# Narrower L/X slot block, a shared one-hot buffer, and a reordered finish across Pool, PE, ACT and DVE

A Trainium2 kernel in raw Bass, reviewed for correctness before it was run.

## The reference

~~~python
import numpy as np
import jax
import jax.numpy as jnp
def _softmax(x, axis=-1):
    return jax.nn.softmax(x, axis=axis)
def _gelu(x):
    return jax.nn.gelu(x, approximate=True)
def _silu(x):
    return jax.nn.silu(x)
def _sigmoid(x):
    return jax.nn.sigmoid(x)
def _layernorm(x, axis=-1, eps=1e-05):
    m = jnp.mean(x, axis=axis, keepdims=True)
    v = jnp.var(x, axis=axis, keepdims=True)
    return (x - m) / jnp.sqrt(v + eps)
def _scatter_add(tgt, idx, src, axis=0):
    return tgt.at[idx].add(src)
def _segment_sum(src, seg, n):
    return jax.ops.segment_sum(src, seg, n)
kernel_name = 'mk_adj_seq_d1_adj_r2_9e42ae'
def setup_inputs(seed: int=0):
    np.random.seed(seed)
    _w = jnp.asarray
    def _rec_inputs():
        import jax
        import jax.numpy as jnp
        _gk = jax.random.key(seed)
        x = -0.003407 + 1.001 * jax.random.normal(jax.random.fold_in(_gk, 1), (2048, 128), jnp.float32)
        _a = jax.random.bernoulli(jax.random.fold_in(_gk, 2), 0.00195312, (2048, 2048))
        adj = _a.astype(jnp.int32)
        return (x, adj)
    x, adj = _rec_inputs()
    def _L0_gnn_setup():
        import jax, jax.numpy as jnp
        import numpy as np
        LAYER_IDX = 2
        T = 5
        K = 2
        EXP_DILATION = False
        QUANTILES = (0.25, 0.5, 0.75)
        SELF_RATIO = 0.5
        USE_SELF = True
        RESIDUAL = True
        key = jax.random.key(seed)
        kx, ka, kw = jax.random.split(key, 3)
        N, D = (512, 128)
        x = jax.random.normal(kx, (N, D), dtype=jnp.float32)
        A = (jax.random.uniform(ka, (N, N)) < 0.05).astype(jnp.int32)
        W = jax.random.normal(kw, (D, D), dtype=jnp.float32) / np.sqrt(D).astype(np.float32)
        b = jnp.zeros((D,), dtype=jnp.float32)
        return {'x': x, 'A': A, 'W': W, 'b': b}
    _L0_gnn_all = _L0_gnn_setup()
    _L0_gnn_in = {k: v for k, v in _L0_gnn_all.items() if k in ('W', 'b')}
    del _L0_gnn_all
    return {'x': x, 'adj': adj, 'L0_gnn_W': _L0_gnn_in['W'], 'L0_gnn_b': _L0_gnn_in['b']}
def reference(x, adj, L0_gnn_W, L0_gnn_b):
    import jax
    import jax.numpy as jnp
    def _L0_gnn_ref(x, A, W, b):
        import jax, jax.numpy as jnp
        import numpy as np
        LAYER_IDX = 2
        T = 5
        K = 2
        EXP_DILATION = False
        QUANTILES = (0.25, 0.5, 0.75)
        SELF_RATIO = 0.5
        USE_SELF = True
        RESIDUAL = True
        N, D = x.shape
        mask = A != 0
        rank = jnp.cumsum(mask.astype(jnp.int32), axis=1) - 1
        num_nbr = mask.sum(axis=1)
        m_i = jnp.where(num_nbr > T, jnp.ceil(num_nbr / K).astype(jnp.int32), jnp.int32(1))
        skip = m_i * (2 ** (LAYER_IDX - 1) if EXP_DILATION else 1)
        remove = mask & ((rank + 1) % skip[:, None] == 0)
        keep = mask & ~remove
        n_keep = keep.sum(axis=1)
        big = jnp.finfo(x.dtype).max
        vals = jnp.where(keep[:, :, None], x[None, :, :], big)
        svals = jnp.sort(vals, axis=1)
        w_q = jnp.asarray(1.0 / len(QUANTILES), x.dtype)
        agg = jnp.zeros((N, D), x.dtype)
        for q in QUANTILES:
            idx = jnp.maximum(jnp.ceil(q * n_keep).astype(jnp.int32) - 1, 0)
            picked = jnp.take_along_axis(svals, idx[:, None, None], axis=1)[:, 0, :]
            agg = agg + w_q * picked
        agg = jnp.where((n_keep > 0)[:, None], agg, jnp.zeros((), x.dtype))
        if USE_SELF:
            agg = (1.0 - SELF_RATIO) * agg + SELF_RATIO * x
        out = agg @ W.T + b
        if RESIDUAL:
            out = out + x
        return out
    x = _L0_gnn_ref(x, adj, L0_gnn_W, L0_gnn_b)
    return x
_drawn_inputs = setup_inputs
def setup_inputs(seed=0):
    import zlib
    import numpy as np
    out = dict(_drawn_inputs(seed))
    spreads = {'L0_gnn_b': (0.0, 0.1)}
    factors = {}
    for name, (base, spread) in spreads.items():
        noise = np.random.default_rng([zlib.crc32(name.encode()), seed]).standard_normal(out[name].shape)
        drawn = base * np.exp(spread * noise) if base else spread * noise
        out[name] = jnp.asarray(drawn.astype(out[name].dtype))
    for name, factor in factors.items():
        out[name] = (out[name] * factor).astype(out[name].dtype)
    return out
~~~

## The kernel before

This version passed the check below.

Parts that the change does not touch are left out, as marked.

~~~python
from contextlib import ExitStack
import numpy as np
import concourse.bass as bass
from concourse import mybir
F32 = mybir.dt.float32
F16 = mybir.dt.float16
BF16 = mybir.dt.bfloat16
I32 = mybir.dt.int32
U32 = mybir.dt.uint32
ALU = mybir.AluOpType
ACT = mybir.ActivationFunctionType
AX = mybir.AxisListType
P = 128
N = 2048
D = 128
NT = N // P
BITS = 4
GROUPS = N // BITS
QUARTERS = 4
GQ = GROUPS // QUARTERS
WORDS = 8 * QUARTERS
BIG = float(np.finfo(np.float32).max)
THIRD = float(np.float32(1.0 / 3.0))
MAGIC = float(3 << 22)
S, M, L, X = range(4)
LEAST, MOST = (6, 7, 9, 13), (6, 8, 12, 16)
M_RANKS = (0, 1, 2, 4, 5, 6)
S_RANKS = (0, 1, 3, 4)
MR, SR = len(M_RANKS), len(S_RANKS)
SIDE = 7
class Phase:
    def __init__(self, lo, hi, xcap):
        self.lo, self.hi, self.tiles = lo, hi, hi - lo
        self.caps = (P, P, LSLOTS - xcap, xcap)
        self.lcap = LSLOTS - xcap
LSLOTS = P // 2
BLOCKS = 3
G_M, G_S = SIDE, SIDE + MR
NG = SIDE + MR + SR
PHASES = (Phase(0, NT // 2, 4), Phase(NT // 2, NT, 4))
OFFS = lambda ph: (2 * P, P, 0, ph.lcap)
ACT_TILES = (9, 11, 13)
FIELDS = 2 * WORDS + 3
MASKS = 4
RING = 8
H_DIAG, H_ID, H_TRI, H_ONES, H_GRP, H_TP, H_SLOT = np.cumsum([0, 4 * P, P, P, P, GROUPS, 2 * NT]).tolist()
H_END = H_SLOT + BLOCKS * P
C_ID, C_LEAST, C_MOST, C_LO, C_HI, C_V, C_CAP = np.cumsum([0, P, 4, 4, 4, 4, SIDE + 1]).tolist()
C_END = C_CAP + 16
def constants():
    h = np.zeros((P, H_END), np.float16)
    eye = np.eye(P)
    for b in range(BITS):
# ... lines 54 to 76 left out
def build(nc, x, adj, w, b, hconst, cconst, out):
    ctx = ExitStack()
    with ctx:
        def sb(name, shape, dt):
            return ctx.enter_context(nc.sbuf_tensor(name, shape, dt))
        def pb(name, shape, dt):
            return ctx.enter_context(nc.psum_tensor(name, shape, dt))
        def sem(name):
            return ctx.enter_context(nc.semaphore(name))
        A = sb("A", [P, RING, N], I32)
# ... lines 87 to 101 left out
        onerow = sb("onerow", [1, P], F32)
        codes = sb("codes", [P, NT, WORDS], I32)
        part = sb("part", [P, NT, 2, WORDS], I32)
        rec = sb("rec", [P, NT, FIELDS], F16)
        cnt = sb("cnt", [P, NT], F32)
        full = sb("full", [P, NT], F32)
        ok = sb("ok", [P, NT], F32)
        placed = sb("placed", [P, NT], F32)
        slot = sb("slot", [P, NT], F32)
        fb = sb("fb", [P, NT], F16)
        class Bufs:
            def __init__(self, f, ph):
                def own(name, shape, dt):
                    return sb(f"{name}{f}", shape, dt)
                nb = BLOCKS
                self.ge = own("ge", [P, 4, ph.tiles], F32)
                self.le = own("le", [P, 4, ph.tiles], F32)
                self.cls = own("cls", [P, 4, ph.tiles], F16)
                self.fits = own("fits", [P, 4, ph.tiles], F32)
                self.at = own("at", [P, 4, ph.tiles], F32)
                self.hot = own("hot", [P, 2, nb * P], F16)
                self.R = own("R", [P, nb, FIELDS], F32)
                self.rid = own("rid", [P, nb], F32)
                self.none = own("none", [P, nb], F32)
                self.rown = own("rown", [P, nb], I32)
                self.bits = own("bits", [P, nb, WORDS], I32)
                self.bit = own("bit", [P, BITS, nb, WORDS], I32)
                self.keys = own("keys", [P, nb, BITS, WORDS], F32)
                self.keyr = own("keyr", [P, BITS * WORDS], F32)
                self.top = own("top", [P, nb + 1, 8], F32)
                self.eq = own("eq", [P, 4], F32)
                self.em = own("em", [P, 4], F32)
                self.lv = own("lv", [P, 8], F32)
                self.lk = own("lk", [P, 4, 8], F32)
                self.lkv = own("lkv", [P, 8], F32)
                self.nbL = own("nbL", [P, 8], I32)
                self.nb = own("nb", [P, nb - 1, 8], I32)
                self.G = own("G", [P, NG, D], F32)
                self.diagw = own("diagw", [LSLOTS, 4, LSLOTS], F16)
                self.Lraw = own("Lraw", [P, SIDE, P], F32)
                self.small = own("small", [P, LSLOTS, 8], F32)
                xcap = LSLOTS - ph.lcap
                self.xpos = own("xpos", [P, xcap, 2 * SIDE], F32)
                self.large = own("large", [P, xcap, 8], F32)
                self.sums = own("sums", [P, 2, LSLOTS], F32)
                self.sumt = own("sumt", [P, 2, LSLOTS], F32)
                self.agg = own("agg", [P, 2, D], F32)
                self.s_part = sem(f"s_part{f}")
                self.s_rec = sem(f"s_rec{f}")
                self.s_cls = sem(f"s_cls{f}")
                self.s_bef = sem(f"s_bef{f}")
                self.s_hot = sem(f"s_hot{f}")
                self.s_put = sem(f"s_put{f}")
                self.s_R = sem(f"s_R{f}")
                self.s_nbL = sem(f"s_nbL{f}")
                self.s_nb = sem(f"s_nb{f}")
                self.s_row = sem(f"s_row{f}")
                self.s_fill = sem(f"s_fill{f}")
                self.s_g = [sem(f"s_g{f}_{g}") for g in range(NG)]
                self.s_dw = sem(f"s_dw{f}")
                self.s_lw = sem(f"s_lw{f}")
                self.s_lt = sem(f"s_lt{f}")
                self.s_lraw = sem(f"s_lraw{f}")
                self.s_agg = [sem(f"s_agg{f}_{k}") for k in range(2)]
                self.s_aggL = sem(f"s_aggL{f}")
        B = [Bufs(f, ph) for f, ph in enumerate(PHASES)]
        scr = sb("scr", [P, 12, D], F32)
        m3 = sb("m3", [P, 4, D], F32)
        s4 = sb("s4", [P, 6, D], F32)
        ENDS = ((0, 2), (0, 1), (None, 0), (1, 1), (1, 2))
        ends = range(len(ENDS))
        aggT = sb("aggT", [P, len(ENDS), P], F32)
        endrow = sb("endrow", [P, len(ENDS)], I32)
        own = sb("own", [P, len(ENDS), D], F32)
        y = sb("y", [P, len(ENDS), D], F32)
        fbn = sb("fbn", [P, 1], I32)
        fbnf = sb("fbnf", [P, 1], F32)
# ... lines 179 to 193 left out
        rowlist = nc.dram_tensor("rowlist", (N, 1), I32, kind="Internal").ap()
        ps_code = pb("ps_code", [P, 2, GROUPS], F32)
        ps_misc = pb("ps_misc", [P, 512], F32)
        ps_rec = pb("ps_rec", [P, 512], F32)
        ps_t = pb("ps_t", [P, 2, 512], F32)
        ps_o = pb("ps_o", [P, 2, 512], F32)
        fbcount = ps_misc[:, 64:64 + NT]
        fbfront = ps_misc[:, 96:96 + NT]
        fout = ps_misc[0:1, 128:128 + D]
        finish = [ps_o[:, 0, 0:D], ps_code[:, 0, 0:D], ps_code[:, 1, 0:D], ps_rec[:, 0:D]]
        def before(ph):
            return ps_misc[:, 0:4 * ph.tiles].rearrange("p (c t) -> p c t", c=4)
        def lweight():
            return ps_misc[:, 256:256 + 4 * LSLOTS].rearrange("p (h r) -> p h r", h=4)
        recs = ps_rec[:, 0:BLOCKS * FIELDS].rearrange("p (k f) -> p k f", k=BLOCKS)
        s_adj = [sem(f"s_adj{t}") for t in range(NT)]
        s_h = sem("s_h")
        s_c = sem("s_c")
        s_w = sem("s_w")
        s_b = sem("s_b")
# ... lines 214 to 232 left out
        s_bo = sem("s_bo")
        s_bc = sem("s_bc")
        s_bst = sem("s_bst")
        s_y = sem("s_y")
        s_yc = sem("s_yc")
        s_one = sem("s_one")
        s_fb = sem("s_fb")
        s_fbc = sem("s_fbc")
        s_fbn = sem("s_fbn")
        s_fpre = sem("s_fpre")
        s_fat = sem("s_fat")
        s_list = sem("s_list")
        s_fa = sem("s_fa")
# ... lines 246 to 250 left out
        def made(t):
            return sum((i in ACT_TILES) == (t in ACT_TILES) for i in range(t + 1))
        def mask_made(engine, t):
            engine.wait_ge(s_amask if t in ACT_TILES else s_mask, made(t))
        def counted(engine, tiles):
            theirs = sum(t in ACT_TILES for t in range(tiles))
            engine.wait_ge(s_cnt[0], tiles - theirs)
            if theirs:
                engine.wait_ge(s_cnt[1], theirs)
        block = ctx.enter_context(nc.Block())
        @block.sync
        def _(sp):
            for t in range(NT):
# ... lines 264 to 266 left out
                if t == 0:
                    sp.dma_start(hc[:], hconst).then_inc(s_h, 16)
                if t == 1:
                    sp.dma_start(cc[:], cconst).then_inc(s_c, 16)
                    sp.dma_start(wsb[:], w).then_inc(s_w, 16)
                    sp.dma_start(brow[:], b).then_inc(s_b, 16)
# ... lines 273 to 277 left out
            sp.wait_ge(s_bst, 64)
            sp.wait_ge(s_fbn, 1)
            sp.wait_ge(s_sc, 16 * len(ENDS))
            n = sp.value_load(fbn[0:1, 0:1], min_val=0, max_val=N)
            with sp.If(n > 0):
# ... lines 283 to 285 left out
                with sp.Fori(0, n) as i:
# ... lines 287 to 291 left out
                    sp.sem_inc(s_fs, 1)
        @block.gpsimd
        def _(pool):
            for u in B:
                nc.gpsimd.memset(u.G[:, 0:SIDE, :], BIG).then_inc(u.s_fill, 1)
                nc.gpsimd.memset(u.G[:, SIDE:, :], 0.0).then_inc(u.s_fill, 1)
            nc.gpsimd.memset(own[:], 0.0).then_inc(B[1].s_fill, 1)
            def gather(to, source, index, done):
                nc.gpsimd.indirect_dma_start(
                    to, None, source[:, :], bass.IndirectOffsetOnAxis(ap=index.bitcast(U32), axis=0),
                    bounds_check=N - 1, oob_is_err=False).then_inc(done, 16)
            def gather_own(e):
                gather(own[:, e, :], out, endrow[:, e:e + 1], s_own[e])
            for f, u in enumerate(B):
                pool.wait_ge(u.s_fill, 2 + f)
                pool.wait_ge(u.s_nbL, 1)
                for j in range(SIDE):
                    gather(u.G[:, j, :], x, u.nbL[:, j:j + 1], u.s_g[j])
                pool.wait_ge(u.s_nb, 1)
                orders = [[(G_M + j, 0, r) for j, r in enumerate(M_RANKS)],
                          [(G_S + j, 1, r) for j, r in enumerate(S_RANKS)]]
                for g, k, r in sum(orders[::-1] if f == 0 else orders, []):
                    gather(u.G[:, g, :], x, u.nb[:, k, r:r + 1], u.s_g[g])
            pool.wait_ge(B[1].s_fill, 3)
            pool.wait_ge(s_bst, 64)
            pool.wait_ge(s_endrow, 2)
            for e in ends:
                gather_own(e)
            for e in ends:
                pool.wait_ge(s_own[e], 16)
            for e in ends:
                pool.wait_ge(s_yc, e + 1)
                nc.gpsimd.indirect_dma_start(
                    out[:, :], bass.IndirectOffsetOnAxis(ap=endrow[:, e:e + 1].bitcast(U32), axis=0),
                    y[:, e, :], None, bounds_check=N - 1, oob_is_err=False).then_inc(s_sc, 16)
            pool.wait_ge(s_sc, 16 * len(ENDS))
            pool.wait_ge(s_fbn, 1)
            n = pool.value_load(fbn[0:1, 0:1], min_val=0, max_val=N)
            with pool.If(n > 0):
                pool.wait_ge(s_fat, 1)
                for t in range(NT):
                    nc.gpsimd.indirect_dma_start(
                        rowlist[:, :], bass.IndirectOffsetOnAxis(ap=fbat[:, t:t + 1].bitcast(U32), axis=0),
                        fbrow[:, t:t + 1], None, bounds_check=N - 1, oob_is_err=False).then_inc(s_list, 16)
        @block.scalar
        def _(act):
            copy = nc.scalar.copy
            def record(f):
# ... lines 340 to 347 left out
                act.wait_ge(u.s_part, 1)
                copy(rec[:, r, 0:2 * WORDS], part[:, r].rearrange("p t a w -> p t (a w)")).then_inc(u.s_rec, 1)
            def compacted(f):
                ph, u = PHASES[f], B[f]
                act.wait_ge(u.s_put, ph.tiles)
                copy(u.bits[:], recs[:, :, WORDS:2 * WORDS]).then_inc(u.s_R, 1)
                copy(u.R[:], recs).then_inc(u.s_R, 1)
            def base_rows(g):
                act.wait_ge(s_bt, g + 1)
                copy(xT[:, g * 512:(g + 1) * 512], ps_o[:, 1, :]).then_inc(s_btc, 1)
                act.wait_ge(s_bo, g + 1)
                copy(base[:, 4 * g:4 * g + 4, :].rearrange("p k d -> p (k d)"), ps_o[:, 0, :]).then_inc(s_bc, 1)
            def block0(f):
                u = B[f]
                for c, k in enumerate((4, SIDE - 4)):
                    act.wait_ge(u.s_lt, c + 1)
                    nc.scalar.activation(u.Lraw[:, 4 * c:4 * c + k, :].rearrange("p j q -> p (j q)"),
                                         ps_t[:, c, 0:k * P], ACT.Copy, scale=-THIRD / 2).then_inc(u.s_lraw, 1)
            def make_mask(t):
                act.wait_ge(s_adj[t], 16)
                if t >= MASKS:
                    act.wait_ge(s_code, t - MASKS + 1)
                    act.wait_ge(s_cnt[(t - MASKS) in ACT_TILES], made(t - MASKS))
                m = mask[:, t % MASKS, :]
# ... lines 372 to 377 left out
            for t in range(NT):
# ... lines 379 to 387 left out
                if t == 2:
                    act.wait_ge(s_wt, 1)
                    copy(wT[:], ps_t[:, 0, 0:D]).then_inc(s_wc, 1)
                if t == PHASES[0].hi - 1:
                    record(0)
# ... lines 393 to 399 left out
            for e in ends:
                if ENDS[e][1] == 0:
                    block0(1)
                else:
                    act.wait_ge(s_at, sum(ENDS[i][1] > 0 for i in range(e + 1)))
                    nc.scalar.activation(aggT[:, e, :], ps_o[:, 1, 0:P], ACT.Copy, scale=THIRD / 2).then_inc(s_ac, 1)
        @block.tensor
        def _(pe):
            ident = cc[:, C_ID:C_ID + P]
            pe.wait_ge(s_h, 16)
            def compact(f):
                ph, u = PHASES[f], B[f]
                pe.wait_ge(u.s_cls, 1)
                pe.matmul(before(ph), hc[:, H_TRI:H_TRI + P], u.cls[:], start=True, stop=False)
                for t in range(ph.tiles - 1):
                    last = pe.matmul(before(ph)[:, :, t + 1:], hc[:, H_ONES:H_ONES + P],
                                     u.cls[:, :, t:t + 1].to_broadcast([P, 4, ph.tiles - 1 - t]),
                                     start=False, stop=(t == ph.tiles - 2))
                last.then_inc(u.s_bef, 1)
                pe.wait_ge(u.s_rec, 1)
                if f:
                    pe.wait_ge(B[f - 1].s_R, 2)
                for t in range(ph.tiles):
                    pe.wait_ge(u.s_hot, t + 1)
                    for k in range(BLOCKS):
                        last = pe.matmul(recs[:, k, :], u.hot[:, t % 2, k * P:(k + 1) * P],
                                         rec[:, ph.lo + t, :], start=(t == 0 and k == 0),
                                         stop=(t == ph.tiles - 1), skip_group_check=True)
                    last.then_inc(u.s_put, 1)
            def base_rows(g):
                if g == 0:
                    pe.wait_ge(s_x, 16)
                    pe.wait_ge(s_wti, 1)
                    pe.wait_ge(s_bp, 1)
                for k in range(4):
                    last = pe.transpose(ps_o[:, 1, k * P:(k + 1) * P], xs[:, 4 * g + k, :], ident)
                last.then_inc(s_bt, 1)
                if g:
                    pe.wait_ge(s_bc, g)
                for i in range(3):
                    pe.matmul(ps_o[:, 0, :], oneb[:], bparts[:, i].rearrange("p k d -> p (k d)"),
                              start=(i == 0), stop=False, skip_group_check=True)
                pe.wait_ge(s_btc, g + 1)
                for k in range(4):
                    last = pe.matmul(ps_o[:, 0, k * D:(k + 1) * D], xT[:, (4 * g + k) * P:(4 * g + k + 1) * P],
                                     wTi[:], start=False, stop=True, skip_group_check=True)
                last.then_inc(s_bo, 1)
            def block0(f):
                u = B[f]
                pe.wait_ge(u.s_dw, 1)
                if f:
                    pe.wait_ge(B[0].s_aggL, 1)
                    pe.wait_ge(B[0].s_lraw, 2)
                pe.matmul(lweight(), hc[0:LSLOTS, H_ONES:H_ONES + P], u.diagw[:],
                          start=True, stop=True).then_inc(u.s_lw, 1)
                for j in range(SIDE):
                    pe.wait_ge(u.s_g[j], 16)
                    last = pe.transpose(ps_t[:, j // 4, (j % 4) * P:(j % 4 + 1) * P], u.G[:, j, :], ident)
                    if j in (3, SIDE - 1):
                        last.then_inc(u.s_lt, 1)
            for t in range(NT):
                mask_made(pe, t)
                if t >= 2:
                    pe.wait_ge(s_word, t - 1)
                for q in range(BITS):
                    pe.matmul(ps_code[:, t % 2, :], hc[:, H_DIAG + q * P:H_DIAG + (q + 1) * P],
                              mask[:, t % MASKS, q * GROUPS:(q + 1) * GROUPS], start=(q == 0), stop=False)
                pe.matmul(ps_code[:, t % 2, :], hc[:, H_ID:H_ID + P], hc[:, H_GRP:H_GRP + GROUPS],
                          start=False, stop=True).then_inc(s_code, 1)
                if t == 1:
                    pe.wait_ge(s_c, 16)
                    pe.wait_ge(s_w, 16)
                    pe.transpose(ps_t[:, 0, 0:D], wsb[:], ident).then_inc(s_wt, 1)
                if t == PHASES[0].hi:
                    compact(0)
            compact(1)
            block0(0)
            for g in range(4):
                base_rows(g)
            pe.wait_ge(s_fb, 1)
            pe.wait_ge(B[0].s_aggL, 1)
            pe.matmul(fbcount, hc[:, H_ONES:H_ONES + P], fb[:], start=True, stop=True).then_inc(s_fbc, 1)
            pe.wait_ge(s_fbn, 1)
            pe.wait_ge(s_bc, 4)
            pe.wait_ge(s_word, NT)
            pe.wait_ge(B[1].s_R, 2)
            n = 0
            for e in ends:
                f, k = ENDS[e]
                if k == 0:
                    block0(1)
                    pe.wait_ge(B[1].s_aggL, 1)
                else:
                    pe.wait_ge(B[f].s_agg[k - 1], 1)
                    if n:
                        pe.wait_ge(s_ac, n)
                    n += 1
                    pe.transpose(ps_o[:, 1, 0:P], B[f].agg[:, k - 1, :], ident).then_inc(s_at, 1)
                    pe.wait_ge(s_ac, n)
                if e >= len(finish):
                    pe.wait_ge(s_yc, e + 1 - len(finish))
                pe.matmul(finish[e % len(finish)], aggT[:, e, :], wT[:], start=True, stop=True).then_inc(s_y, 1)
            n = pe.value_load(fbn[0:1, 0:1], min_val=0, max_val=N)
            with pe.If(n > 0):
                pe.matmul(fbfront, hc[:, H_TRI:H_TRI + P], fb[:], start=True, stop=False)
                for t in range(NT - 1):
                    last = pe.matmul(fbfront[:, t + 1:NT], hc[:, H_ONES:H_ONES + P],
                                     fb[:, t:t + 1].to_broadcast([P, NT - 1 - t]), start=False, stop=(t == NT - 2))
                last.then_inc(s_fpre, 1)
                with pe.Fori(0, n) as i:
                    pe.wait_ge(s_fc, i + 1)
                    pe.matmul(fout, fcol[:], wT[:], start=True, stop=False)
                    pe.matmul(fout, fxcol[:], wTi[:], start=False, stop=False)
                    pe.matmul(fout, onerow[:, 0:1], brow[:], start=False, stop=True).then_inc(s_fp, 1)
        @block.vector
        def _(dve):
            V = nc.vector
            steps = [0]
            def step(instruction):
                steps[0] += 1
                return instruction.then_inc(s_v, 1)
            def settle():
                dve.wait_ge(s_v, steps[0])
            def network(layers, start, pool, final):
                place, free = dict(start), list(pool)
                uses = {}
# ... lines 526 to 543 left out
            def make_mask(t):
                dve.wait_ge(s_adj[t], 16)
                if t >= MASKS:
                    dve.wait_ge(s_code, t - MASKS + 1)
                    dve.wait_ge(s_cnt[(t - MASKS) in ACT_TILES], made(t - MASKS))
                V.tensor_scalar(mask[:, t % MASKS, :], A[:, t % RING, :], 0.0, None, ALU.not_equal).then_inc(s_mask, 1)
            def search(t):
                dve.wait_ge(s_code, t + 1)
                for q in range(QUARTERS):
                    last = V.max(codes[:, t, 8 * q:8 * q + 8], ps_code[:, t % 2, q * GQ:(q + 1) * GQ])
                last.then_inc(s_word, 1)
            def neighbours(f, meanwhile):
                ph, u = PHASES[f], B[f]
                r = slice(ph.lo, ph.hi)
                wide = [P, 4, ph.tiles]
                def const(at):
                    return cc[:, at:at + 4].unsqueeze(2).to_broadcast(wide)
                dve.wait_ge(s_word, ph.hi)
# ... lines 562 to 570 left out
                step(V.tensor_scalar(ok[:, r], full[:, r], float(GROUPS), None, ALU.is_lt))
                step(V.tensor_tensor(u.ge[:], u.ge[:], u.le[:], ALU.mult))
                settle()
                V.tensor_tensor(u.cls[:], u.ge[:], ok[:, r].unsqueeze(1).to_broadcast(wide), ALU.mult).then_inc(u.s_cls, 1)
                meanwhile(0)
                dve.wait_ge(u.s_cls, 1)
                dve.wait_ge(u.s_bef, 1)
                step(V.tensor_tensor(u.le[:], before(ph), const(C_CAP + 8 * f), ALU.is_lt))
                step(V.tensor_tensor(u.at[:], before(ph), const(C_CAP + 8 * f + 4), ALU.add))
                settle()
                step(V.tensor_tensor(u.fits[:], u.le[:], u.cls[:], ALU.mult))
                settle()
                step(V.tensor_tensor(u.at[:], u.at[:], u.fits[:], ALU.mult))
                settle()
                step(V.tensor_reduce(slot[:, r], u.at[:].rearrange("p c t -> p t c"), AX.X, ALU.add))
                settle()
                for t in range(ph.tiles):
                    if t >= 2:
                        dve.wait_ge(u.s_put, t - 1)
                    V.tensor_scalar(u.hot[:, t % 2, :], hc[:, H_SLOT:H_END],
                                    slot[:, ph.lo + t:ph.lo + t + 1], None, ALU.is_equal).then_inc(u.s_hot, 1)
                step(V.tensor_reduce(placed[:, r], u.fits[:].rearrange("p c t -> p t c"), AX.X, ALU.add))
                settle()
                last = V.scalar_tensor_tensor(fb[:, r], cnt[:, r], float(LEAST[0]), placed[:, r], ALU.is_ge, ALU.subtract)
                if f == len(PHASES) - 1:
                    last.then_inc(s_fb, 1)
                def decode(blocks):
                    for q in range(BITS):
                        step(V.tensor_scalar(u.bit[:, q, blocks], u.bits[:, blocks], q, 1,
                                             ALU.logical_shift_right, ALU.bitwise_and))
                    settle()
                    dve.wait_ge(u.s_R, 2)
                    for q in range(BITS):
                        step(V.scalar_tensor_tensor(u.keys[:, blocks, q, :], u.R[:, blocks, 0:WORDS],
                                                    float(1 + GROUPS * (BITS - 1 - q)), u.bit[:, q, blocks],
                                                    ALU.add, ALU.mult))
                meanwhile(1)
                dve.wait_ge(u.s_R, 1)
                decode(slice(0, 1))
                n_slot = u.R[:, 0, 2 * WORDS + 2:2 * WORDS + 3]
                step(V.tensor_scalar(u.eq[:], cc[:, C_LO:C_LO + 4], n_slot, None, ALU.is_equal))
                step(V.tensor_scalar(u.lv[:], cc[:, C_V:C_V + 8], n_slot, None, ALU.is_le))
                settle()
                step(V.scalar_tensor_tensor(u.em[:], cc[:, C_HI:C_HI + 4], n_slot, u.eq[:], ALU.is_equal, ALU.add))
                flat = u.keys[:].rearrange("p k b w -> p k (b w)")
                step(V.max(u.top[:, 0, :], flat[:, 0, :]))
                settle()
                step(V.match_replace(u.keyr[:], u.top[:, 0, :], flat[:, 0, :], 0.0))
                settle()
                step(V.max(u.top[:, 1, :], u.keyr[:]))
                settle()
                tl = u.top[:, 0:2, :].rearrange("p a b -> p (a b)")
                h = LSLOTS
                step(V.tensor_scalar(u.lk[h:P, 0, :], tl[h:P, 5:13], u.em[h:P, 0:1], None, ALU.mult))
                step(V.tensor_tensor(u.lkv[0:h, :], tl[0:h, 0:8], u.lv[0:h, :], ALU.mult))
                for i in range(1, 4):
                    settle()
                    step(V.scalar_tensor_tensor(u.lk[h:P, i, :], tl[h:P, 5 + i:13 + i], u.em[h:P, i:i + 1],
                                                u.lk[h:P, i - 1, :], ALU.mult, ALU.add))
                settle()
                step(V.tensor_tensor(u.lkv[h:P, :], u.lk[h:P, 3, :], u.lv[h:P, :], ALU.mult))
                settle()
                V.tensor_scalar(u.nbL[:], u.lkv[:], -1.0, float(N), ALU.mult, ALU.add).then_inc(u.s_nbL, 1)
                decode(slice(1, BLOCKS))
                settle()
                for k in range(1, BLOCKS):
                    step(V.max(u.top[:, 1 + k, :], flat[:, k, :]))
                settle()
                V.tensor_scalar(u.nb[:], u.top[:, 2:, :], -1.0, float(N), ALU.mult, ALU.add).then_inc(u.s_nb, 1)
                step(V.scalar_tensor_tensor(u.rid[:], u.R[:, :, 2 * WORDS], float(P), u.R[:, :, 2 * WORDS + 1],
                                            ALU.mult, ALU.add))
                step(V.tensor_scalar(u.none[:], u.R[:, :, 2 * WORDS + 2], 0.0, float(2 * N), ALU.is_equal, ALU.mult))
                settle()
                step(V.tensor_tensor(u.rown[:], u.rid[:], u.none[:], ALU.add))
                settle()
                side = slice(f * LSLOTS, (f + 1) * LSLOTS)
                V.tensor_copy(endrow[side, 2:3], u.rown[side, 0:1])
                for e, (g, k) in enumerate(ENDS):
                    if g == f:
                        last = V.tensor_copy(endrow[:, e:e + 1], u.rown[:, k:k + 1])
                last.then_inc(s_endrow, 1)
                for i in range(4):
                    last = V.tensor_scalar(u.diagw[:, i, :], hc[0:h, H_ID:H_ID + h], u.em[0:h, i:i + 1], None, ALU.mult)
                last.then_inc(u.s_dw, 1)
            def classes_lx(f):
                ph, u = PHASES[f], B[f]
                n, lc = LSLOTS, ph.lcap
                dve.wait_ge(u.s_lraw, 2)
                raw = u.Lraw[:].rearrange("p j (c r) -> p r j c", c=2)
                for i in range(n):
                    step(V.max(u.small[:, i, :], raw[:, i]))
                for i in range(n - lc):
                    step(V.tensor_scalar(u.xpos[:, i, :].rearrange("p (j c) -> p j c", c=2), raw[:, lc + i], -1.0,
                                         None, ALU.mult))
                settle()
                for i in range(n - lc):
                    step(V.max(u.large[:, i, :], u.xpos[:, i, :]))
                settle()
                def rank(k, xs):
                    return u.small[:, lc:n, k] if xs else u.small[:, 0:lc, k]
                def rank_from_top(k):
                    return u.large[:, :, 2 * SIDE - 1 - k]
                for i, (a, b, xs) in enumerate(((1, 3, 0), (2, 4, 0), (2, 5, 1), (3, 6, 1))):
                    o = u.sumt[:, i % 2, lc:n] if xs else u.sumt[:, i % 2, 0:lc]
                    step(V.tensor_tensor(o, rank(a, xs), rank(b, xs), ALU.add))
                settle()
                step(V.tensor_tensor(u.sums[:, 0, 0:lc], u.sumt[:, 0, 0:lc], rank(5, 0), ALU.add))
                step(V.tensor_tensor(u.sums[:, 1, 0:lc], u.sumt[:, 1, 0:lc], rank(7, 0), ALU.add))
                step(V.tensor_tensor(u.sums[:, 0, lc:n], u.sumt[:, 0, lc:n], rank_from_top(8), ALU.subtract))
                step(V.tensor_tensor(u.sums[:, 1, lc:n], u.sumt[:, 1, lc:n], rank_from_top(10), ALU.subtract))
                settle()
                dve.wait_ge(u.s_lw, 1)
                lw = lweight()
                step(V.tensor_tensor(u.sumt[:, :, 0:lc], lw[:, 0:2, 0:lc], u.sums[:, :, 0:lc], ALU.mult))
                step(V.tensor_tensor(u.sumt[:, :, lc:n], lw[:, 2:4, lc:n], u.sums[:, :, lc:n], ALU.mult))
                settle()
                V.scalar_tensor_tensor(aggT[:, 2, f * n:(f + 1) * n], u.sumt[:, 0, :], -1.0, u.sumt[:, 1, :], ALU.mult,
                                       ALU.subtract).then_inc(u.s_aggL, 1)
            def class_s(f):
                u = B[f]
                for g in range(G_S, NG):
                    dve.wait_ge(u.s_g[g], 16)
                g0, g1, g2, g3 = [u.G[:, g, :] for g in range(G_S, NG)]
                v = [s4[:, i] for i in range(6)]
                step(V.tensor_tensor(v[0], g0, g1, ALU.min))
                step(V.tensor_tensor(v[1], g0, g1, ALU.max))
                step(V.tensor_tensor(v[2], g2, g3, ALU.min))
                step(V.tensor_tensor(v[3], g2, g3, ALU.max))
                settle()
                step(V.tensor_tensor(v[4], v[1], v[3], ALU.min))
# ... lines 701 to 703 left out
                dve.wait_ge(u.s_agg[1], 1)
            def class_m(f):
                u = B[f]
                for g in range(G_M, G_S):
                    dve.wait_ge(u.s_g[g], 16)
                network([[(0, 5), (1, 3), (2, 4)], [(1, 2), (3, 4)], [(0, 3), (2, 5)], [(0, 1), (2, 3), (4, 5)],
                         [(1, 2), (3, 4)]],
# ... lines 711 to 715 left out
                dve.wait_ge(u.s_agg[0], 1)
            def end(e):
                dve.wait_ge(s_y, e + 1)
                dve.wait_ge(s_own[e], 16)
                V.tensor_tensor(y[:, e, :], finish[e % len(finish)], own[:, e, :], ALU.add).then_inc(s_yc, 1)
            def tile(t):
                if t + 2 < NT and t + 2 not in ACT_TILES:
# ... lines 723 to 726 left out
            for t in range(PHASES[0].hi):
# ... lines 728 to 730 left out
                dve.wait_ge(s_wc, 1)
                V.scalar_tensor_tensor(wTi[:], wT[:], 0.5, cc[:, C_ID:C_ID + P], ALU.mult, ALU.add).then_inc(s_wti, 1)
                dve.wait_ge(s_b, 16)
                for k in range(4):
# ... lines 735 to 742 left out
                    left = bleft[:, i]
                V.tensor_copy(bparts[:, 2], left).then_inc(s_bp, 1)
            neighbours(0, lambda k: tile(PHASES[0].hi + k))
            for t in range(PHASES[0].hi + 2, NT):
                tile(t)
            neighbours(1, lambda k: None)
            classes_lx(0)
            dve.wait_ge(s_fbc, 1)
            step(V.tensor_reduce(fbnf[:], fbcount, AX.X, ALU.add))
            settle()
            V.tensor_copy(fbn[:], fbnf[:]).then_inc(s_fbn, 1)
            class_s(0)
            class_m(0)
            end(0)
            end(1)
            classes_lx(1)
            class_m(1)
            end(2)
            class_s(1)
            end(3)
            end(4)
            dve.wait_ge(s_fbn, 1)
            n = dve.value_load(fbn[0:1, 0:1], min_val=0, max_val=N)
            with dve.If(n > 0):
                is_nb, rnk = A[:, 1, :].bitcast(F32), A[:, 2, :].bitcast(F32)
                kept, vals, below = A[:, 3, :], A[:, 4, :].bitcast(F32), A[:, 5, :].bitcast(F32)
                ones = A[:, 6, :].bitcast(F32)
                V.memset(ones, 1.0)
                tp = hc[:, H_TP:H_SLOT].rearrange("p (t a) -> p t a", a=2)
                dve.wait_ge(s_fpre, 1)
                V.tensor_scalar(fbpos[:], fb[:], -2.0 * N, 2.0 * N, ALU.mult, ALU.add)
                dve.drain()
                V.tensor_tensor(fbat[:], fbpos[:], fbfront, ALU.add)
                V.scalar_tensor_tensor(fbrow[:], tp[:, :, 0], float(P), tp[:, :, 1], ALU.mult, ALU.add).then_inc(s_fat, 1)
                dve.wait_ge(s_list, 16 * NT)
                with dve.Fori(0, n) as i:
# ... lines 779 to 829 left out
def kernel(x, adj, L0_gnn_W, L0_gnn_b):
# ... lines 831 to 842 left out
    args = [nc.dram_tensor(k, a.shape, mybir.dt.from_np(a.dtype), kind="ExternalInput").ap()
            for k, a in arrays.items()]
    out = nc.dram_tensor("out_dram", (N, D), F32, kind="ExternalOutput").ap()
# ... lines 846 to 848 left out
~~~

## The change

The L and X classes now use 40 slots per phase instead of 64, which shrinks the per-slot sorting, the evacuation of `ps_t` and the weight matmul. The unused columns of `aggT` are zeroed once by the Pool engine. One shared `hot` buffer with a slot per tile replaces two two-deep ones, so DVE no longer waits for PE tile by tile. The mixed L/X end moves to last place, with the second phase's gathers, neighbour decoding and DVE class work reordered to match, and the fallback count moves behind the second end.

~~~diff
--- before.py
+++ after.py
@@ -30,11 +30,12 @@
 SIDE = 7
 class Phase:
     def __init__(self, lo, hi, xcap):
         self.lo, self.hi, self.tiles = lo, hi, hi - lo
-        self.caps = (P, P, LSLOTS - xcap, xcap)
-        self.lcap = LSLOTS - xcap
+        self.caps = (P, P, LUSED - xcap, xcap)
+        self.lcap = LUSED - xcap
 LSLOTS = P // 2
+LUSED = 40
 BLOCKS = 3
 G_M, G_S = SIDE, SIDE + MR
 NG = SIDE + MR + SR
 PHASES = (Phase(0, NT // 2, 4), Phase(NT // 2, NT, 4))
@@ -108,8 +109,9 @@
         ok = sb("ok", [P, NT], F32)
         placed = sb("placed", [P, NT], F32)
         slot = sb("slot", [P, NT], F32)
         fb = sb("fb", [P, NT], F16)
+        hot = sb("hot", [P, max(ph.tiles for ph in PHASES), BLOCKS * P], F16)
         class Bufs:
             def __init__(self, f, ph):
                 def own(name, shape, dt):
                     return sb(f"{name}{f}", shape, dt)
@@ -118,9 +120,8 @@
                 self.le = own("le", [P, 4, ph.tiles], F32)
                 self.cls = own("cls", [P, 4, ph.tiles], F16)
                 self.fits = own("fits", [P, 4, ph.tiles], F32)
                 self.at = own("at", [P, 4, ph.tiles], F32)
-                self.hot = own("hot", [P, 2, nb * P], F16)
                 self.R = own("R", [P, nb, FIELDS], F32)
                 self.rid = own("rid", [P, nb], F32)
                 self.none = own("none", [P, nb], F32)
                 self.rown = own("rown", [P, nb], I32)
@@ -136,16 +137,16 @@
                 self.lkv = own("lkv", [P, 8], F32)
                 self.nbL = own("nbL", [P, 8], I32)
                 self.nb = own("nb", [P, nb - 1, 8], I32)
                 self.G = own("G", [P, NG, D], F32)
-                self.diagw = own("diagw", [LSLOTS, 4, LSLOTS], F16)
-                self.Lraw = own("Lraw", [P, SIDE, P], F32)
-                self.small = own("small", [P, LSLOTS, 8], F32)
-                xcap = LSLOTS - ph.lcap
+                self.diagw = own("diagw", [LSLOTS, 4, LUSED], F16)
+                self.Lraw = own("Lraw", [P, SIDE, 2, LUSED], F32)
+                self.small = own("small", [P, LUSED, 8], F32)
+                xcap = LUSED - ph.lcap
                 self.xpos = own("xpos", [P, xcap, 2 * SIDE], F32)
                 self.large = own("large", [P, xcap, 8], F32)
-                self.sums = own("sums", [P, 2, LSLOTS], F32)
-                self.sumt = own("sumt", [P, 2, LSLOTS], F32)
+                self.sums = own("sums", [P, 2, LUSED], F32)
+                self.sumt = own("sumt", [P, 2, LUSED], F32)
                 self.agg = own("agg", [P, 2, D], F32)
                 self.s_part = sem(f"s_part{f}")
                 self.s_rec = sem(f"s_rec{f}")
                 self.s_cls = sem(f"s_cls{f}")
@@ -167,9 +168,9 @@
         B = [Bufs(f, ph) for f, ph in enumerate(PHASES)]
         scr = sb("scr", [P, 12, D], F32)
         m3 = sb("m3", [P, 4, D], F32)
         s4 = sb("s4", [P, 6, D], F32)
-        ENDS = ((0, 2), (0, 1), (None, 0), (1, 1), (1, 2))
+        ENDS = ((0, 2), (0, 1), (1, 1), (1, 2), (None, 0))
         ends = range(len(ENDS))
         aggT = sb("aggT", [P, len(ENDS), P], F32)
         endrow = sb("endrow", [P, len(ENDS)], I32)
         own = sb("own", [P, len(ENDS), D], F32)
@@ -203,9 +204,9 @@
         finish = [ps_o[:, 0, 0:D], ps_code[:, 0, 0:D], ps_code[:, 1, 0:D], ps_rec[:, 0:D]]
         def before(ph):
             return ps_misc[:, 0:4 * ph.tiles].rearrange("p (c t) -> p c t", c=4)
         def lweight():
-            return ps_misc[:, 256:256 + 4 * LSLOTS].rearrange("p (h r) -> p h r", h=4)
+            return ps_misc[:, 256:256 + 4 * LUSED].rearrange("p (h r) -> p h r", h=4)
         recs = ps_rec[:, 0:BLOCKS * FIELDS].rearrange("p (k f) -> p k f", k=BLOCKS)
         s_adj = [sem(f"s_adj{t}") for t in range(NT)]
         s_h = sem("s_h")
         s_c = sem("s_c")
@@ -235,8 +236,9 @@
         s_bst = sem("s_bst")
         s_y = sem("s_y")
         s_yc = sem("s_yc")
         s_one = sem("s_one")
+        s_fill = sem("s_fill")
         s_fb = sem("s_fb")
         s_fbc = sem("s_fbc")
         s_fbn = sem("s_fbn")
         s_fpre = sem("s_fpre")
@@ -295,25 +297,31 @@
             for u in B:
                 nc.gpsimd.memset(u.G[:, 0:SIDE, :], BIG).then_inc(u.s_fill, 1)
                 nc.gpsimd.memset(u.G[:, SIDE:, :], 0.0).then_inc(u.s_fill, 1)
             nc.gpsimd.memset(own[:], 0.0).then_inc(B[1].s_fill, 1)
+            nc.gpsimd.memset(aggT[:], 0.0).then_inc(s_fill, 1)
             def gather(to, source, index, done):
                 nc.gpsimd.indirect_dma_start(
                     to, None, source[:, :], bass.IndirectOffsetOnAxis(ap=index.bitcast(U32), axis=0),
                     bounds_check=N - 1, oob_is_err=False).then_inc(done, 16)
             def gather_own(e):
                 gather(own[:, e, :], out, endrow[:, e:e + 1], s_own[e])
-            for f, u in enumerate(B):
-                pool.wait_ge(u.s_fill, 2 + f)
+            def gather_lx(u):
                 pool.wait_ge(u.s_nbL, 1)
                 for j in range(SIDE):
                     gather(u.G[:, j, :], x, u.nbL[:, j:j + 1], u.s_g[j])
+            def gather_k(u, k, at, ranks):
                 pool.wait_ge(u.s_nb, 1)
-                orders = [[(G_M + j, 0, r) for j, r in enumerate(M_RANKS)],
-                          [(G_S + j, 1, r) for j, r in enumerate(S_RANKS)]]
-                for g, k, r in sum(orders[::-1] if f == 0 else orders, []):
-                    gather(u.G[:, g, :], x, u.nb[:, k, r:r + 1], u.s_g[g])
+                for j, r in enumerate(ranks):
+                    gather(u.G[:, at + j, :], x, u.nb[:, k, r:r + 1], u.s_g[at + j])
+            pool.wait_ge(B[0].s_fill, 2)
+            gather_lx(B[0])
+            gather_k(B[0], 1, G_S, S_RANKS)
+            gather_k(B[0], 0, G_M, M_RANKS)
             pool.wait_ge(B[1].s_fill, 3)
+            gather_k(B[1], 0, G_M, M_RANKS)
+            gather_k(B[1], 1, G_S, S_RANKS)
+            gather_lx(B[1])
             pool.wait_ge(s_bst, 64)
             pool.wait_ge(s_endrow, 2)
             for e in ends:
                 gather_own(e)
@@ -360,10 +368,11 @@
             def block0(f):
                 u = B[f]
                 for c, k in enumerate((4, SIDE - 4)):
                     act.wait_ge(u.s_lt, c + 1)
-                    nc.scalar.activation(u.Lraw[:, 4 * c:4 * c + k, :].rearrange("p j q -> p (j q)"),
-                                         ps_t[:, c, 0:k * P], ACT.Copy, scale=-THIRD / 2).then_inc(u.s_lraw, 1)
+                    sides = ps_t[:, c, 0:k * P].rearrange("p (j c r) -> p (j c) r", c=2, r=LSLOTS)
+                    nc.scalar.activation(u.Lraw[:, 4 * c:4 * c + k].rearrange("p j c r -> p (j c) r"),
+                                         sides[:, :, 0:LUSED], ACT.Copy, scale=-THIRD / 2).then_inc(u.s_lraw, 1)
             def make_mask(t):
                 act.wait_ge(s_adj[t], 16)
                 if t >= MASKS:
                     act.wait_ge(s_code, t - MASKS + 1)
@@ -421,9 +430,9 @@
                     pe.wait_ge(B[f - 1].s_R, 2)
                 for t in range(ph.tiles):
                     pe.wait_ge(u.s_hot, t + 1)
                     for k in range(BLOCKS):
-                        last = pe.matmul(recs[:, k, :], u.hot[:, t % 2, k * P:(k + 1) * P],
+                        last = pe.matmul(recs[:, k, :], hot[:, t, k * P:(k + 1) * P],
                                          rec[:, ph.lo + t, :], start=(t == 0 and k == 0),
                                          stop=(t == ph.tiles - 1), skip_group_check=True)
                     last.then_inc(u.s_put, 1)
             def base_rows(g):
@@ -475,19 +484,16 @@
             compact(1)
             block0(0)
             for g in range(4):
                 base_rows(g)
-            pe.wait_ge(s_fb, 1)
-            pe.wait_ge(B[0].s_aggL, 1)
-            pe.matmul(fbcount, hc[:, H_ONES:H_ONES + P], fb[:], start=True, stop=True).then_inc(s_fbc, 1)
-            pe.wait_ge(s_fbn, 1)
             pe.wait_ge(s_bc, 4)
             pe.wait_ge(s_word, NT)
             pe.wait_ge(B[1].s_R, 2)
             n = 0
             for e in ends:
                 f, k = ENDS[e]
                 if k == 0:
+                    pe.wait_ge(s_fbn, 1)
                     block0(1)
                     pe.wait_ge(B[1].s_aggL, 1)
                 else:
                     pe.wait_ge(B[f].s_agg[k - 1], 1)
@@ -498,8 +504,12 @@
                     pe.wait_ge(s_ac, n)
                 if e >= len(finish):
                     pe.wait_ge(s_yc, e + 1 - len(finish))
                 pe.matmul(finish[e % len(finish)], aggT[:, e, :], wT[:], start=True, stop=True).then_inc(s_y, 1)
+                if e == 1:
+                    pe.wait_ge(s_fb, 1)
+                    pe.wait_ge(B[0].s_aggL, 1)
+                    pe.matmul(fbcount, hc[:, H_ONES:H_ONES + P], fb[:], start=True, stop=True).then_inc(s_fbc, 1)
             n = pe.value_load(fbn[0:1, 0:1], min_val=0, max_val=N)
             with pe.If(n > 0):
                 pe.matmul(fbfront, hc[:, H_TRI:H_TRI + P], fb[:], start=True, stop=False)
                 for t in range(NT - 1):
@@ -583,12 +593,12 @@
                 step(V.tensor_tensor(u.at[:], u.at[:], u.fits[:], ALU.mult))
                 settle()
                 step(V.tensor_reduce(slot[:, r], u.at[:].rearrange("p c t -> p t c"), AX.X, ALU.add))
                 settle()
+                if f:
+                    dve.wait_ge(B[f - 1].s_put, PHASES[f - 1].tiles)
                 for t in range(ph.tiles):
-                    if t >= 2:
-                        dve.wait_ge(u.s_put, t - 1)
-                    V.tensor_scalar(u.hot[:, t % 2, :], hc[:, H_SLOT:H_END],
+                    V.tensor_scalar(hot[:, t, :], hc[:, H_SLOT:H_END],
                                     slot[:, ph.lo + t:ph.lo + t + 1], None, ALU.is_equal).then_inc(u.s_hot, 1)
                 step(V.tensor_reduce(placed[:, r], u.fits[:].rearrange("p c t -> p t c"), AX.X, ALU.add))
                 settle()
                 last = V.scalar_tensor_tensor(fb[:, r], cnt[:, r], float(LEAST[0]), placed[:, r], ALU.is_ge, ALU.subtract)
@@ -604,60 +614,68 @@
                         step(V.scalar_tensor_tensor(u.keys[:, blocks, q, :], u.R[:, blocks, 0:WORDS],
                                                     float(1 + GROUPS * (BITS - 1 - q)), u.bit[:, q, blocks],
                                                     ALU.add, ALU.mult))
                 meanwhile(1)
+                flat = u.keys[:].rearrange("p k b w -> p k (b w)")
+                h = LSLOTS
+                def neighbours_lx():
+                    decode(slice(0, 1))
+                    n_slot = u.R[:, 0, 2 * WORDS + 2:2 * WORDS + 3]
+                    step(V.tensor_scalar(u.eq[:], cc[:, C_LO:C_LO + 4], n_slot, None, ALU.is_equal))
+                    step(V.tensor_scalar(u.lv[:], cc[:, C_V:C_V + 8], n_slot, None, ALU.is_le))
+                    settle()
+                    step(V.scalar_tensor_tensor(u.em[:], cc[:, C_HI:C_HI + 4], n_slot, u.eq[:], ALU.is_equal, ALU.add))
+                    step(V.max(u.top[:, 0, :], flat[:, 0, :]))
+                    settle()
+                    step(V.match_replace(u.keyr[:], u.top[:, 0, :], flat[:, 0, :], 0.0))
+                    settle()
+                    step(V.max(u.top[:, 1, :], u.keyr[:]))
+                    settle()
+                    tl = u.top[:, 0:2, :].rearrange("p a b -> p (a b)")
+                    step(V.tensor_scalar(u.lk[h:P, 0, :], tl[h:P, 5:13], u.em[h:P, 0:1], None, ALU.mult))
+                    step(V.tensor_tensor(u.lkv[0:h, :], tl[0:h, 0:8], u.lv[0:h, :], ALU.mult))
+                    for i in range(1, 4):
+                        settle()
+                        step(V.scalar_tensor_tensor(u.lk[h:P, i, :], tl[h:P, 5 + i:13 + i], u.em[h:P, i:i + 1],
+                                                    u.lk[h:P, i - 1, :], ALU.mult, ALU.add))
+                    settle()
+                    step(V.tensor_tensor(u.lkv[h:P, :], u.lk[h:P, 3, :], u.lv[h:P, :], ALU.mult))
+                    settle()
+                    V.tensor_scalar(u.nbL[:], u.lkv[:], -1.0, float(N), ALU.mult, ALU.add).then_inc(u.s_nbL, 1)
+                def neighbours_ms():
+                    decode(slice(1, BLOCKS))
+                    settle()
+                    for k in range(1, BLOCKS):
+                        step(V.max(u.top[:, 1 + k, :], flat[:, k, :]))
+                    settle()
+                    V.tensor_scalar(u.nb[:], u.top[:, 2:, :], -1.0, float(N), ALU.mult, ALU.add).then_inc(u.s_nb, 1)
                 dve.wait_ge(u.s_R, 1)
-                decode(slice(0, 1))
-                n_slot = u.R[:, 0, 2 * WORDS + 2:2 * WORDS + 3]
-                step(V.tensor_scalar(u.eq[:], cc[:, C_LO:C_LO + 4], n_slot, None, ALU.is_equal))
-                step(V.tensor_scalar(u.lv[:], cc[:, C_V:C_V + 8], n_slot, None, ALU.is_le))
-                settle()
-                step(V.scalar_tensor_tensor(u.em[:], cc[:, C_HI:C_HI + 4], n_slot, u.eq[:], ALU.is_equal, ALU.add))
-                flat = u.keys[:].rearrange("p k b w -> p k (b w)")
-                step(V.max(u.top[:, 0, :], flat[:, 0, :]))
-                settle()
-                step(V.match_replace(u.keyr[:], u.top[:, 0, :], flat[:, 0, :], 0.0))
-                settle()
-                step(V.max(u.top[:, 1, :], u.keyr[:]))
-                settle()
-                tl = u.top[:, 0:2, :].rearrange("p a b -> p (a b)")
-                h = LSLOTS
-                step(V.tensor_scalar(u.lk[h:P, 0, :], tl[h:P, 5:13], u.em[h:P, 0:1], None, ALU.mult))
-                step(V.tensor_tensor(u.lkv[0:h, :], tl[0:h, 0:8], u.lv[0:h, :], ALU.mult))
-                for i in range(1, 4):
-                    settle()
-                    step(V.scalar_tensor_tensor(u.lk[h:P, i, :], tl[h:P, 5 + i:13 + i], u.em[h:P, i:i + 1],
-                                                u.lk[h:P, i - 1, :], ALU.mult, ALU.add))
-                settle()
-                step(V.tensor_tensor(u.lkv[h:P, :], u.lk[h:P, 3, :], u.lv[h:P, :], ALU.mult))
-                settle()
-                V.tensor_scalar(u.nbL[:], u.lkv[:], -1.0, float(N), ALU.mult, ALU.add).then_inc(u.s_nbL, 1)
-                decode(slice(1, BLOCKS))
-                settle()
-                for k in range(1, BLOCKS):
-                    step(V.max(u.top[:, 1 + k, :], flat[:, k, :]))
-                settle()
-                V.tensor_scalar(u.nb[:], u.top[:, 2:, :], -1.0, float(N), ALU.mult, ALU.add).then_inc(u.s_nb, 1)
+                if f == 0:
+                    neighbours_lx()
+                    neighbours_ms()
+                else:
+                    neighbours_ms()
+                    neighbours_lx()
                 step(V.scalar_tensor_tensor(u.rid[:], u.R[:, :, 2 * WORDS], float(P), u.R[:, :, 2 * WORDS + 1],
                                             ALU.mult, ALU.add))
                 step(V.tensor_scalar(u.none[:], u.R[:, :, 2 * WORDS + 2], 0.0, float(2 * N), ALU.is_equal, ALU.mult))
                 settle()
                 step(V.tensor_tensor(u.rown[:], u.rid[:], u.none[:], ALU.add))
                 settle()
                 side = slice(f * LSLOTS, (f + 1) * LSLOTS)
-                V.tensor_copy(endrow[side, 2:3], u.rown[side, 0:1])
+                V.tensor_copy(endrow[side, len(ENDS) - 1:], u.rown[side, 0:1])
                 for e, (g, k) in enumerate(ENDS):
                     if g == f:
                         last = V.tensor_copy(endrow[:, e:e + 1], u.rown[:, k:k + 1])
                 last.then_inc(s_endrow, 1)
                 for i in range(4):
-                    last = V.tensor_scalar(u.diagw[:, i, :], hc[0:h, H_ID:H_ID + h], u.em[0:h, i:i + 1], None, ALU.mult)
+                    last = V.tensor_scalar(u.diagw[:, i, :], hc[0:h, H_ID:H_ID + LUSED], u.em[0:h, i:i + 1], None, ALU.mult)
                 last.then_inc(u.s_dw, 1)
             def classes_lx(f):
                 ph, u = PHASES[f], B[f]
-                n, lc = LSLOTS, ph.lcap
+                n, lc = LUSED, ph.lcap
                 dve.wait_ge(u.s_lraw, 2)
-                raw = u.Lraw[:].rearrange("p j (c r) -> p r j c", c=2)
+                raw = u.Lraw[:].rearrange("p j c r -> p r j c")
                 for i in range(n):
                     step(V.max(u.small[:, i, :], raw[:, i]))
                 for i in range(n - lc):
                     step(V.tensor_scalar(u.xpos[:, i, :].rearrange("p (j c) -> p j c", c=2), raw[:, lc + i], -1.0,
@@ -683,9 +701,9 @@
                 lw = lweight()
                 step(V.tensor_tensor(u.sumt[:, :, 0:lc], lw[:, 0:2, 0:lc], u.sums[:, :, 0:lc], ALU.mult))
                 step(V.tensor_tensor(u.sumt[:, :, lc:n], lw[:, 2:4, lc:n], u.sums[:, :, lc:n], ALU.mult))
                 settle()
-                V.scalar_tensor_tensor(aggT[:, 2, f * n:(f + 1) * n], u.sumt[:, 0, :], -1.0, u.sumt[:, 1, :], ALU.mult,
+                V.scalar_tensor_tensor(aggT[:, ENDS.index((None, 0)), f * LSLOTS:f * LSLOTS + n], u.sumt[:, 0, :], -1.0, u.sumt[:, 1, :], ALU.mult,
                                        ALU.subtract).then_inc(u.s_aggL, 1)
             def class_s(f):
                 u = B[f]
                 for g in range(G_S, NG):
@@ -745,21 +763,22 @@
             neighbours(0, lambda k: tile(PHASES[0].hi + k))
             for t in range(PHASES[0].hi + 2, NT):
                 tile(t)
             neighbours(1, lambda k: None)
+            class_s(0)
+            class_m(0)
+            dve.wait_ge(s_fill, 1)
             classes_lx(0)
+            class_m(1)
+            end(0)
+            end(1)
             dve.wait_ge(s_fbc, 1)
             step(V.tensor_reduce(fbnf[:], fbcount, AX.X, ALU.add))
             settle()
             V.tensor_copy(fbn[:], fbnf[:]).then_inc(s_fbn, 1)
-            class_s(0)
-            class_m(0)
-            end(0)
-            end(1)
+            class_s(1)
             classes_lx(1)
-            class_m(1)
             end(2)
-            class_s(1)
             end(3)
             end(4)
             dve.wait_ge(s_fbn, 1)
             n = dve.value_load(fbn[0:1, 0:1], min_val=0, max_val=N)
~~~

## The check

The check is the build for the chip, then a run in the instruction-level simulator with its race detector on. The run must end, and the outputs must be finite and agree with the reference within bounds. The ways it can end:

A. it passes
B. a data race: two accesses to the same memory (SBUF, PSUM or DRAM) that nothing orders, a PSUM bank conflict among them
C. a semaphore race: a wait that different increments can meet, or an increment or clear that is not ordered with a wait and can change what the wait sees
D. deadlock or hang: instructions wait on each other for ever, whether the build finds the cycle, the simulator stops, or the run times out
E. NaN or inf turns up in an output or on the way
F. wrong values: finite, but they differ from the reference by more than the check allows
G. a read of memory that was never written or still holds another tile's data, or an access out of bounds
H. the build refuses the kernel: no space, an operand or instruction that the hardware rules do not allow, or a check of the builder such as low-precision accumulation
I. the chip stops the program with an error

## The review, before the run

**Slots and layout.** `caps` becomes (128, 128, 36, 4), with X starting at `lcap` = 36. About 22 L rows and well under one X row are expected per phase, and overflow goes to the fallback path. Empty slots still decode to index N, which the bounds check skips. `diagw` [64,4,40] against ones [64,128] gives 160 columns at `ps_misc` 256..415, inside the bank. ACT reads `sides[:, :, 0:LUSED]` as [P,2k,40] into a matching contiguous `Lraw` slice. `raw[:, i]` is still 14 elements. Safe.

**SBUF space.** `hot` adds 3 KiB per partition. The `Lraw`, `small` and `sums`/`sumt` cuts save more than that. Safe.

**`hot`.** Phase 1 rewrites it only after `dve.wait_ge(B[f - 1].s_put, PHASES[f - 1].tiles)`, which is 8 of 8 increments. PE reads tile t after `s_hot >= t + 1`. Safe.

**`neighbours_ms` before `neighbours_lx`.** `decode` waits `s_R >= 2` before reading `R`. The `settle()` calls still separate keys, max and `nb`, and `top` blocks 0:2 and 2: are disjoint. Safe.

**Gathers.** Block and rank indices match the old tuples. `B[1].s_fill >= 3` precedes all `B[1].G` and `own` gathers. Safe.

**PSUM.**
- `fbcount` is written after `B[0].s_aggL`, so DVE has finished with the first `lweight`.
- `block0(1)` waits `s_fbn`, so `fbcount` has been read.
- The last end reuses `finish[0]` after `s_yc >= 1`.
- `ps_o` banks 0 and 1, the two `ps_code` banks and `ps_rec` stay separate.

**Deadlock.** PE ends 0 and 1 need `class_s(0)` and `class_m(0)`, which run first on DVE. `fbcount` needs `classes_lx(0)`, which comes next. End 2 needs `class_m(1)` and end 3 needs `class_s(1)`. End 4 needs `s_fbn`, the L gathers and `end(0)`. ACT reaches `block0(1)` after four `s_at` increments, the same order as PE. No cycle.

**`aggT`, the least trusted place.** Pool now runs `nc.gpsimd.memset(aggT[:], 0.0).then_inc(s_fill, 1)`. It covers all five end slots, not just the last, which alone has gaps.

The new `s_fill` has a single waiter: `dve.wait_ge(s_fill, 1)`, placed after `class_s(0)` and `class_m(0)`. That orders the memset before DVE's writes to slot 4, and through `s_aggL` before PE's read of it.

ACT also writes this buffer: `nc.scalar.activation(aggT[:, e, :], ps_o[:, 1, 0:P], ...)`. For e = 0 the chain backwards is:
- ACT waits `s_at >= 1`, set by the PE transpose.
- PE waits `B[0].s_agg[1]`, set by `class_s(0)`.
- `class_s(0)` waits the `B[0]` gathers.

DVE raises that semaphore before it reaches the `s_fill` wait. For e = 1 the source is `class_m(0)`, also before it. From e = 2 on, PE has waited `B[0].s_aggL`, so those writes are covered.

The gathers do not close the gap by semaphore. Pool waits `B[0].s_fill >= 2` before them, which proves only the first two memsets complete. `B[1].s_fill >= 3` proves the first five. The `aggT` memset is the sixth and nothing on Pool waits for it.

What remains is program order from a Pool memset to a later Pool-issued DMA. The Trainium skill's GPSIMD Engine Reference says completion gates what waits on the instruction's semaphore and does not hold back the next Pool instruction. The code elsewhere follows that rule: memset to gather is always joined by an explicit wait, and DVE waits on its own semaphores.

So the memset's write and ACT's writes of `aggT[:, 0]` and `aggT[:, 1]` are unordered. In time they are far apart, so values would be right. A race detector working on ordering should still report a write-write race. It would miss this only if it counts Pool program order into the DMA as completion.

Clearing only `aggT[:, 4, :]`, or an ACT wait on `s_fill` before its end loop, would close it.

Chances: A 0.30, B 0.59, C 0.02, D 0.02, E 0.01, F 0.02, G 0.02, H 0.02, I 0.00.

Forecast: B.

## The result

The version failed with a data race.

~~~text
RaceCondition: Single-core race (core 0)
WRITE(aggT) without proper synchronization with prior op WRITE(aggT) which is Pool instruction #10, but this WRITE is only synchronized with Pool instructions through #6.
Prior Instruction I-155 :  PL Memset out=[dt.float32@aggT_set:[[640, 128], [1, 640]]] mode=Const constant=0  update:S[s_fill]++1
Current Instruction I-475 : ACT Activation wait:S[s_at]>=1 out=[dt.float32@aggT_set:[[640, 128], [1, 128]]] in=[dt.float32@ps_o_set+512:[[1024, 128], [1, 128]], 0, 0.1666666716337204, 0] func=ActivationFunctionType.Copy  update:S[s_ac]++1
~~~

## The repair

A later version passed the same check. Against the failing version:

~~~diff
--- before.py
+++ after.py
@@ -292,19 +292,19 @@
                     sp.dma_start(out[bass.ds(row, 1), :], frow[:]).then_inc(s_fo, 16)
                     sp.wait_ge(s_fo, i * 16 + 16)
                     sp.sem_inc(s_fs, 1)
         @block.gpsimd
         def _(pool):
             for u in B:
                 nc.gpsimd.memset(u.G[:, 0:SIDE, :], BIG).then_inc(u.s_fill, 1)
                 nc.gpsimd.memset(u.G[:, SIDE:, :], 0.0).then_inc(u.s_fill, 1)
             nc.gpsimd.memset(own[:], 0.0).then_inc(B[1].s_fill, 1)
-            nc.gpsimd.memset(aggT[:], 0.0).then_inc(s_fill, 1)
+            nc.gpsimd.memset(aggT[:, len(ENDS) - 1, :], 0.0).then_inc(s_fill, 1)
             def gather(to, source, index, done):
                 nc.gpsimd.indirect_dma_start(
                     to, None, source[:, :], bass.IndirectOffsetOnAxis(ap=index.bitcast(U32), axis=0),
                     bounds_check=N - 1, oob_is_err=False).then_inc(done, 16)
             def gather_own(e):
                 gather(own[:, e, :], out, endrow[:, e:e + 1], s_own[e])
             def gather_lx(u):
                 pool.wait_ge(u.s_nbL, 1)
                 for j in range(SIDE):
~~~

## Why

**The fault.** In the version before the change, the mixed L/X end filled its slot completely: two phases of 64 columns made 128. With `LUSED` = 40, each phase writes `f * LSLOTS:f * LSLOTS + n`. Columns 40–63 and 104–127 of that slot then have no writer, so the change adds a fill:

`nc.gpsimd.memset(aggT[:], 0.0).then_inc(s_fill, 1)`

It clears all five end slots. The slots of ends 0 to 3 have no gaps, because ACT writes them whole with `nc.scalar.activation(aggT[:, e, :], ps_o[:, 1, 0:P], ...)`. The only wait on the fill is `dve.wait_ge(s_fill, 1)`, which DVE reaches after `class_s(0)` and `class_m(0)`.

**How the message comes about.** The prior write has 640 elements per partition, 5 × 128, which is the whole of `aggT`. The current one has 128 at offset 0 and waits `s_at>=1`. For e = 0, `ENDS[0]` is (0, 2), so the sum ACT waits for is 1; this is end 0.

Traced backwards from that ACT write:
- ACT waits for `s_at`, raised by the PE transpose.
- PE waits `B[0].s_agg[1]`, which belongs to class S of phase 0.
- `class_s(0)` waits for the `B[0]` gathers in `G_S` to `NG`.
- Pool issues those gathers after `pool.wait_ge(B[0].s_fill, 2)`.

That last wait covers the first two memsets only. The `aggT` memset is the sixth. If the six memsets are numbered in a row and it is #10, the second is #6, which matches "only synchronized with Pool instructions through #6". Nothing later in the chain adds `s_fill`.

End 1 has the same gap: its source is `class_m(0)`, whose gathers also precede Pool's wait on `B[1].s_fill`. No message for it is shown, since only one race is reported. Ends 2 and 3 are covered. After end 1, PE waits `B[0].s_aggL`, and DVE raises that only after its `s_fill` wait.

**The repair.** One line changes: the fill becomes `aggT[:, len(ENDS) - 1, :]`. Slot 4 is written elsewhere only by `classes_lx(0)` and `classes_lx(1)` on DVE, and both come after `dve.wait_ge(s_fill, 1)`. PE reads the slot after both `s_aggL` waits. Memset and ACT now share no bytes, and the columns that need zeros still get them. This cures the fault and does not merely silence the check.

The shared `hot` buffer, the 40-slot layouts, the split neighbour decoding and the gather order are the same in the passing version, and none of them removes an order between the fill and ACT's writes. The moved `fbcount` does play a part: the version before the change had `pe.wait_ge(B[0].s_aggL, 1)` ahead of the end loop, and there that wait should have ordered ends 0 and 1 after the fill. The new order of `ENDS` matters only in making the mixed slot the last one. The position of the DVE wait also plays a part: placed ahead of `class_s(0)`, it should have carried the order through `s_agg` to ACT. So should an ACT wait on `s_fill` before its end loop. None of these was run.

**Not settled.** No run shows whether the failing version's output values were right. The Pool numbering before the first memset is not shown either.

## On a chip

Probably no visible harm: the memset is issued near the start and ACT's first `aggT` write follows both neighbour phases, but a memset share landing between ACT's write and PE's read would zero part of end 0's or end 1's aggregate and silently give wrong rows. The Trainium skill's GPSIMD Engine Reference says that an instruction's completion gates only what waits on its semaphore and does not hold back the next Pool instruction on other cores. The estimate of timing rests on the code's order alone; no chip run is shown.

## The review in hindsight

The review forecast B and named the exact pair: the Pool memset of `aggT` against ACT's write of slot 0. The deciding step was to list every writer of `aggT` and then count fills: "Pool waits `B[0].s_fill >= 2` before them, which proves only the first two memsets complete", with the `aggT` memset sixth. The tool's "through #6" against #10 fits that count.

It also refused to treat Pool program order from memset to gather as completion, which was the one argument that could have closed the suspicion. It separated ends 0 and 1 from ends 2 and 3 by the `B[0].s_aggL` wait. Its first suggested cure, clearing only `aggT[:, 4, :]`, is the repair that passed. The 0.30 left on A reflected doubt about how the detector counts Pool order, and the run settled that. No real flaw shows in the argument.

## What to carry to other kernels

When a change adds a fill of a shared buffer, list every engine that reads or writes any byte the fill covers, and find for each what orders it after the fill, such as a chain of semaphores from the fill's own increment or from that of a later compute instruction on the same engine, or an explicit drain. A wait on one engine orders what that engine does afterwards, and other engines through what it signals afterwards; increments it raised earlier carry nothing of that wait. On Pool, count which memsets a wait really covers, because a later gather in program order does not prove an earlier memset complete. In SBUF, filling only the bytes that need the value removes the pairs with other compute engines' writes of other bytes; those that write or read the filled bytes still need to be ordered after the fill.
